# A change to a kernel

A Trainium2 kernel in raw Bass. Each change is traced through the code before it is run; then its result is given, and at the end why.

## The inputs

From the reference program:

~~~python
kernel_name = 'mk_flamingo_gated_d1_seqx_r8_68d43a'
~~~

The reference program's inputs, by name, type and shape:

~~~text
x: float32 [32, 128, 128]
ctx_1024: float32 [32, 128, 128]
g_xattn: float32 [1]
g_ffn: float32 [1]
L0_xattn_Wq: float32 [128, 128]
L0_xattn_bq: float32 [128]
L0_xattn_Wk: float32 [128, 128]
L0_xattn_bk: float32 [128]
L0_xattn_Wv: float32 [128, 128]
L0_xattn_bv: float32 [128]
L0_xattn_Wo: float32 [128, 128]
L0_xattn_bo: float32 [128]
L0_ffn_w_gate: int32 [384, 128]
L0_ffn_w_up: int32 [384, 128]
L0_ffn_w_down: int32 [128, 384]
~~~

## The kernel

This version passes the check below. Parts that the changes do not touch are left out, as marked.

~~~python
from contextlib import ExitStack
import concourse.bass as bass
from concourse import mybir
F32 = mybir.dt.float32
F32R = mybir.dt.float32r
BF16 = mybir.dt.bfloat16
I32 = mybir.dt.int32
ALU = mybir.AluOpType
ACT = mybir.ActivationFunctionType
AX = mybir.AxisListType.X
D = 128
S = 128
HD = 8
GRP = 4
HPG = 4
HEADS = GRP * HPG
ROWS = HPG * HD
NSLOT = 3
KROWS = NSLOT * ROWS
SEQ = 2
T = SEQ * S
HID_T = 3
PAIRS = HEADS // 2
VW = HD + 1
EPS = 1e-5
W_SCALE = 1.0 / 127.0
LEAD = 5
SCORE_SCALE = float(HD) ** -0.5
DMA = 16
HI = 0
LO = {"q": 2, "k": 1}
COPY = {"q": 1, "k": 2}
class Step:
    def __init__(self, i, p, blocks):
        self.i, self.p, self.blocks = i, p, blocks
        self.n = 2 * i + p
    def block(self, k):
        return 2 * self.i + (self.p + k)
    def par(self, k):
        return (self.p + k) % 2
    def half(self, k):
        return self.i + (self.p + k) // 2
    def has(self, k):
        return not isinstance(self.n, int) or 0 <= self.n + k < self.blocks
def build(nc, x, ctx_in, g_xattn, g_ffn, Wq, bq, Wk, bk, Wv, bv, Wo, bo, w_gate, w_up, w_down, out):
    NB = x.shape[0] // SEQ
# ... lines 47 to 49 left out
    with ExitStack() as stack:
        def sb(name, shape, dt=F32):
            return stack.enter_context(nc.sbuf_tensor(name, shape, dt))
        totals = {}
        def sem(name, total):
            s = stack.enter_context(nc.semaphore(name))
            totals[s] = total
            return s
        def wait(eng, s, count):
            if isinstance(count, int):
                count = min(count, totals[s])
                if count <= 0:
                    return
            eng.wait_ge(s, count)
# ... lines 64 to 68 left out
        wqT, wkT, wvT, woT = (sb(n, [D, D]) for n in ("wqT", "wkT", "wvT", "woT"))
        guT = sb("guT", [D, 2, HID_T, D])
        dnT = sb("dnT", [D, HID_T, D])
        ident = sb("ident", [D, D])
# ... lines 73 to 88 left out
        x_in = sb("x_in", [S, 2, SEQ, D])
        c_in = sb("c_in", [S, 2, SEQ, D])
# ... lines 91 to 95 left out
        xn = sb("xn", [S, SEQ, D])
        xcT = sb("xcT", [D, 2, T])
        k_new = sb("k_new", [KROWS, GRP, T], F32R)
        plain = {w: sb(f"{w}_plain", [KROWS, 2, GRP, T], F32R) for w in "qk"}
        wide = {w: sb(f"{w}_wide", [KROWS, 2, GRP, HPG, T], F32R) for w in "qk"}
        v_ones = sb("v_ones", [S, 2, SEQ, HEADS, VW])
# ... lines 102 to 109 left out
        x1 = sb("x1", [S, 2, SEQ, D])
        xn2 = sb("xn2", [S, SEQ, D])
        xn2T = sb("xn2T", [D, T])
        th = sb("th", [D, T])
        gated = sb("gated", [D, T])
        hT = sb("hT", [D, HID_T, T])
        x2 = sb("x2", [S, 2, SEQ, D])
        def bank(name):
            return stack.enter_context(nc.psum_tensor(name, [128, 512], F32))
# ... lines 119 to 121 left out
        ps_t = bank("ps_t")
        ps_g = [bank("ps_g0"), bank("ps_g1")]
        ps_m = bank("ps_m")
        ffn_bank = [ps_m, ps_g[0], ps_g[1]]
        ps_t_bf = ps_t[:, :].bitcast(BF16)
        BT = NB * SEQ
        w_attn_in = sem("w_attn_in", 4 * DMA)
        w_ffn_in = sem("w_ffn_in", 3 * DMA)
        small_in = sem("small_in", 6 * DMA)
        x_loaded = [sem(f"x_loaded{i}", NB // 2 * DMA) for i in range(2)]
        c_loaded = [sem(f"c_loaded{i}", NB // 2 * DMA) for i in range(2)]
        res_loaded = [sem(f"res_loaded{i}", NB // 2 * DMA) for i in range(2)]
        WD = HPG * DMA
# ... lines 135 to 153 left out
        av_done = sem("av_done", BT * GRP)
# ... lines 155 to 159 left out
        down_done = sem("down_done", BT)
        v_done = sem("v_done", NB)
        xc_turned = sem("xc_turned", NB)
        k_done = sem("k_done", NB)
        q_done = sem("q_done", NB)
        xn2_turned = sem("xn2_turned", NB)
# ... lines 166 to 169 left out
        v_ready = sem("v_ready", NB)
        xcT_ready = sem("xcT_ready", NB)
        hi_ready = {w: sem(f"{w}_hi_ready", NB * GRP) for w in "qk"}
        xn2T_ready = sem("xn2T_ready", NB)
        th_ready = sem("th_ready", NB * HID_T)
        max_done = sem("max_done", BT * GRP)
        max_hi = sem("max_hi", BT)
        max_split = sem("max_split", BT)
        lo_ready = {w: sem(f"{w}_lo_ready", NB * GRP) for w in "qk"}
        stats_done = [sem("stats1_done", BT), sem("stats2_done", BT)]
        mean_var_done = [sem("mean_var1_done", BT), sem("mean_var2_done", BT)]
        var_ready = [sem("var1_ready", NB), sem("var2_ready", NB)]
        gated_done = sem("gated_done", NB * HID_T)
        h_ready = sem("h_ready", NB * HID_T)
        o_inv_done = sem("o_inv_done", 2 * BT)
        o_tok_ready = sem("o_tok_ready", 2 * BT)
        x1_ready = sem("x1_ready", BT)
# ... lines 187 to 189 left out
        xn_ready = sem("xn_ready", NB)
        xn2_ready = sem("xn2_ready", NB)
        res_ready = sem("res_ready", NB)
        def run(eng, step, first, last, loop_first, loop_last):
            for n in range(first, loop_first):
                step(Step(n // 2, n % 2, NB))
            with eng.Fori(loop_first // 2, (loop_last + 1) // 2) as i:
                for p in range(2):
                    step(Step(i, p, NB))
            for n in range(loop_last + 1, last + 1):
                step(Step(n // 2, n % 2, NB))
        FIRST, LAST = -2, NB + 1
        LOOP_FIRST, LOOP_LAST = 4, NB - 3
        block = stack.enter_context(nc.Block())
        @block.sync
        def _(sp):
            def load_inputs(st, k):
                n, p = st.block(k), st.par(k)
                wait(sp, xn_ready, n - 1)
                sp.dma_start(x_in[:, p], x_v[n]).then_inc(x_loaded[p], DMA)
                wait(sp, xc_turned, n - 1)
                sp.dma_start(c_in[:, p], c_v[n]).then_inc(c_loaded[p], DMA)
            def step(st):
                n, p = st.n, st.p
                if st.has(0):
                    wait(sp, x1_ready, SEQ * (n - 1))
                    sp.dma_start(x_res[:, p], x_v[st.block(0)]).then_inc(res_loaded[p], DMA)
                if st.has(3):
                    load_inputs(st, 3)
                if st.has(-2):
                    wait(sp, x2_ready, SEQ * (n - 1))
                    sp.dma_start(out_v[st.block(-2)], x2[:, p]).then_inc(stored[p], DMA)
                if st.has(2):
                    def widen(w, src):
                        if isinstance(n, int) and n < 0:
                            wait(sp, cleared[w], n + 3)
                        for j in range(HPG):
                            sp.dma_start(wide[w][j:KROWS:HPG, p, :, j, :].bitcast(F32),
                                         src[j:KROWS:HPG].bitcast(F32)).then_inc(wide_landed[w][p], DMA)
                    def copy_slot(w, tile, landed):
                        sp.dma_start(tile[ROWS * COPY[w]:ROWS * (COPY[w] + 1)].bitcast(F32),
                                     tile[0:ROWS].bitcast(F32)).then_inc(landed, DMA)
                    wait(sp, lo_ready["k"], GRP * (n + 3))
                    copy_slot("k", k_new, k_copied)
                    wait(sp, k_copied, DMA * (n + 3))
                    widen("k", k_new[:, :, :])
                    wait(sp, lo_ready["q"], GRP * (n + 3))
                    copy_slot("q", plain["q"][:, p], plain_landed["q"][p])
                    wait(sp, b_done, 8 * (n + 1))
                    sp.dma_start(plain["k"][:, p].bitcast(F32), k_new[:, :, :].bitcast(F32)
                                 ).then_inc(plain_landed["k"][p], DMA)
                    wait(sp, plain_landed["q"][p], DMA * (st.half(2) + 1))
                    widen("q", plain["q"][:, p])
            load_inputs(Step(-1, 1, NB), 1)
            sp.dma_start(w_nat[:, 0, :], Wq).then_inc(w_attn_in, DMA)
            sp.dma_start(w_nat[:, 1, :], Wk).then_inc(w_attn_in, DMA)
            sp.dma_start(w_nat[:, 2, :], Wv).then_inc(w_attn_in, DMA)
            sp.dma_start(w_nat[:, 3, :], Wo).then_inc(w_attn_in, DMA)
            sp.dma_start(b_row[:, 0, :], bq.unsqueeze(0)).then_inc(small_in, DMA)
            sp.dma_start(b_row[:, 1, :], bk.unsqueeze(0)).then_inc(small_in, DMA)
            sp.dma_start(bv_col[:, :], bv.unsqueeze(1)).then_inc(small_in, DMA)
            sp.dma_start(bo_all[:, :], bo.partition_broadcast(D)).then_inc(small_in, DMA)
            sp.dma_start(gates[:, 0:1], g_xattn.partition_broadcast(D)).then_inc(small_in, DMA)
            sp.dma_start(gates[:, 1:2], g_ffn.partition_broadcast(D)).then_inc(small_in, DMA)
            sp.dma_start(gu_int[:, 0], w_gate.rearrange("(t p) d -> p t d", p=D)).then_inc(w_ffn_in, DMA)
            sp.dma_start(gu_int[:, 1], w_up.rearrange("(t p) d -> p t d", p=D)).then_inc(w_ffn_in, DMA)
            sp.dma_start(dn_int[:, :, :], w_down.rearrange("p (t d) -> p t d", t=HID_T)).then_inc(w_ffn_in, DMA)
            run(sp, step, FIRST, LAST, LOOP_FIRST, LOOP_LAST - 2)
            for p in range(2):
                sp.wait_ge(stored[p], NB // 2 * DMA)
        @block.gpsimd
        def _(pool):
            def normalise(which, src, dst, ready, n):
                wait(pool, var_ready[which], n + 1)
                pool.tensor_tensor(rstd[:, which, :], var_eps[:, which, :], neg_half[:, :],
                                   ALU.pow).then_inc(rstd_done[which], 1)
                wait(pool, rstd_done[which], n + 1)
                pool.tensor_tensor(dst[:, :, :], src,
                                   mean_var[:, which, :, 0].unsqueeze(2).to_broadcast([S, SEQ, D]),
                                   ALU.subtract).then_inc(centred[which], 1)
                wait(pool, centred[which], n + 1)
                pool.tensor_tensor(dst[:, :, :], dst[:, :, :],
                                   rstd[:, which, :].unsqueeze(2).to_broadcast([S, SEQ, D]),
                                   ALU.mult).then_inc(ready, 1)
            def step(st):
                n = st.n
                if st.has(2):
                    wait(pool, xc_turned, n + 2)
                    normalise(0, x_in[:, st.par(2)], xn, xn_ready, st.block(2))
                if st.has(0):
                    wait(pool, res_loaded[st.par(0)], DMA * (st.half(0) + 1))
                    pool.tensor_tensor(x_res[:, st.p], x_res[:, st.p],
                                       out_bias[:, :].unsqueeze(1).to_broadcast([S, SEQ, D]),
                                       ALU.add).then_inc(res_ready, 1)
                if st.has(-1):
                    wait(pool, xn2_turned, n - 1)
                    normalise(1, x1[:, st.par(-1)], xn2, xn2_ready, st.block(-1))
            pool.memset(ident[:, :], 0.0).then_inc(ident_set, 1)
            pool.wait_ge(ident_set, 1)
            pool.affine_select(out=ident[:, :], in_=ident[:, :], compare_op=ALU.not_equal, fill=1.0, base=0,
                               pattern=[[-1, D]], channel_multiplier=1).then_inc(ident_set, 1)
            pool.memset(neg_half[:, :], -0.5).then_inc(ident_set, 1)
            pool.wait_ge(ident_set, 3)
            pool.memset(wide["q"][:, 0].bitcast(F32), 0.0).then_inc(cleared["q"], 1)
            step(Step(-1, 0, NB))
            pool.memset(wide["q"][:, 1].bitcast(F32), 0.0).then_inc(cleared["q"], 1)
            step(Step(-1, 1, NB))
            pool.wait_ge(bias_ready, 1)
            run(pool, step, 0, LAST, LOOP_FIRST, LOOP_LAST)
        @block.vector
        def _(dve):
            def moments(which, src, m, used):
                wait(dve, used, m)
                for b in range(SEQ):
                    dve.bn_stats(stats[:, which, b, :], src[:, b, :]).then_inc(stats_done[which], 1)
                wait(dve, stats_done[which], SEQ * (m + 1))
                dve.memset(wait_word[:, :], 0.0)
                for b in range(SEQ):
                    dve.bn_aggr(mean_var[:, which, b, :], stats[:, which, b, :]).then_inc(mean_var_done[which], 1)
                wait(dve, mean_var_done[which], SEQ * (m + 1))
                dve.tensor_scalar(var_eps[:, which, :], mean_var[:, which, :, 1], EPS, None,
                                  ALU.add).then_inc(var_ready[which], 1)
            def step(st):
                n, p = st.n, st.p
                for u in range(8):
                    b, g = u // GRP, u % GRP
                    if st.has((u + LEAD) // 8):
# ... lines 317 to 322 left out
                        dve.tensor_reduce(neg_max[:, ahead % 2, ga * HPG:(ga + 1) * HPG],
                                          ps_a[:, :].rearrange("p (j k) -> p j k", j=HPG),
                                          AX, ALU.max, negate=True).then_inc(max_done, 1)
                        if ga == GRP - 1:
                            wait(dve, max_done, a + 1)
                            wait(dve, max_turned, nxt)
                            dve.tensor_copy(neg_max_bf[:, 0, :], neg_max[:, ahead % 2, :]).then_inc(max_hi, 1)
                            wait(dve, max_hi, nxt + 1)
                            dve.tensor_tensor(neg_max_bf[:, 1, :], neg_max[:, ahead % 2, :], neg_max_bf[:, 0, :],
                                              ALU.subtract).then_inc(max_split, 1)
                    if g == 3 and st.has(b - 1):
                        t = 2 * n + b - 1
                        pt, bt = st.par(b - 1), 1 - b
                        wait(dve, proj_done, t + 1)
                        wait(dve, res_ready, st.block(b - 1) + 1)
                        wait(dve, x2_ready, t - 3)
                        dve.tensor_tensor(x1[:, pt, bt, :], ps_m[:, 0:D], x_res[:, pt, bt, :],
                                          ALU.add).then_inc(x1_ready, 1)
                    if u == 3 and st.has(-1):
                        wait(dve, x1_ready, SEQ * n)
                        moments(1, x1[:, st.par(-1)], n - 1, xn2_ready)
                    if g == 1 and st.has(b - 1):
# ... lines 345 to 349 left out
                        for i in range(2):
                            dve.reciprocal(o_inv[:, i], o_v[:, :, i, :, VW * i + HD]).then_inc(o_inv_done, 1)
                        wait(dve, o_inv_done, 2 * t + 2)
                        wait(dve, otok_turned, t)
                        for i in range(2):
                            dve.tensor_tensor(tok_v[:, :, :, i, :], o_v[:, :, i, :, VW * i:VW * i + HD],
                                              o_inv[:, i].unsqueeze(3).to_broadcast([S, 2, GRP, HD]),
                                              ALU.mult).then_inc(o_tok_ready, 1)
                    if u < HID_T and st.has(-2):
                        c = HID_T * (n - 2) + u
                        wait(dve, th_ready, c + 1)
                        wait(dve, h_ready, c)
                        dve.scalar_tensor_tensor(out=gated[:, :], in0=th[:, :], scalar=1.0, in1=ffn_bank[u][:, 0:T],
                                                 op0=ALU.add, op1=ALU.mult).then_inc(gated_done, 1)
                        wait(dve, gated_done, c + 1)
                        wait(dve, down_done, SEQ * (n - 2))
                        dve.tensor_tensor(hT[:, u, :], gated[:, :], ffn_bank[u][:, T:2 * T],
                                          ALU.mult).then_inc(h_ready, 1)
                    if u == 0 and st.has(2):
                        wait(dve, x_loaded[st.par(2)], DMA * (st.half(2) + 1))
                        moments(0, x_in[:, st.par(2)], n + 2, xn_ready)
                    if u in (4, 5) and st.has(-2):
                        s = u - 4
                        wait(dve, down_done, SEQ * (n - 2) + s + 1)
                        wait(dve, stored[p], DMA * st.half(-2))
                        dve.tensor_tensor(x2[:, p, s, :], ps_m[:, 0:D], x1[:, p, s, :],
                                          ALU.add).then_inc(x2_ready, 1)
                    for w, c, src, tile, at in (("k", 1, ps_g[0], k_new, (5, 5, 6, 6)),
                                                ("q", 0, ps_g[1], plain["q"][:, p], (6, 7, 7, 7))):
                        for gg in range(GRP):
                            if at[gg] == u and st.has(2):
                                wait(dve, hi_ready[w], GRP * (n + 3))
                                dve.scalar_tensor_tensor(out=tile[ROWS * LO[w]:ROWS * (LO[w] + 1), gg, :],
                                                         in0=src[ROWS * gg:ROWS * (gg + 1), 0:T],
                                                         scalar=b_grp[:, c, gg:gg + 1],
                                                         in1=tile[0:ROWS, gg, :].bitcast(F32),
                                                         op0=ALU.add, op1=ALU.subtract).then_inc(lo_ready[w], 1)
            dve.memset(one[:, :], 1.0).then_inc(consts_set, 1)
            dve.memset(ps_o[:, :], 0.0).then_inc(consts_set, 1)
            dve.memset(v_ones[:, :, :, :, :], 1.0).then_inc(consts_set, 1)
            dve.memset(neg_max_T[:, :, :], 0.0).then_inc(consts_set, 1)
            dve.wait_ge(ident_set, 2)
            dve.tensor_copy(ident_bf[:, :], ident[:, :]).then_inc(consts_set, 1)
            dve.wait_ge(consts_set, 5)
            dve.tensor_tensor(head_sel[:, :, :], ident_bf[:, 0:HEADS].unsqueeze(2).to_broadcast([D, HEADS, D]),
                              ident_bf[:, HEADS:2 * HEADS].unsqueeze(2).to_broadcast([D, HEADS, D]),
                              ALU.add).then_inc(consts_set, 1)
            dve.wait_ge(small_in, 6 * DMA)
            for w in range(2):
# ... lines 399 to 405 left out
            for w, wT in enumerate((wqT, wkT)):
                dve.tensor_copy(wT[:, :].rearrange("p (g d j) -> p g j d", g=GRP, d=HD),
                                ps_g[0][:, D * w:D * (w + 1)].rearrange("p (g j d) -> p g j d", g=GRP, d=HD)
                                ).then_inc(attn_w_ready, 1)
            dve.tensor_copy(wvT[:, :], ps_g[0][:, 2 * D:3 * D]).then_inc(attn_w_ready, 1)
            dve.tensor_scalar(woT[:, :], ps_g[0][:, 3 * D:4 * D], tanh_x[:, :], None, ALU.mult).then_inc(attn_w_ready, 1)
            dve.tensor_copy(b_col[:, :], ps_m[:, 0:2]).then_inc(attn_w_ready, 1)
            dve.tensor_copy(b_grp[:, :, :], ps_m[0:ROWS, 2:2 + 2 * GRP].rearrange("p (w g) -> p w g", w=2)
                            ).then_inc(attn_w_ready, 1)
            dve.wait_ge(bias_summed, 1)
            dve.scalar_tensor_tensor(out=out_bias[:, :], in0=bo_all[:, :], scalar=tanh_x[:, :], in1=ps_a[:, 0:D],
                                     op0=ALU.mult, op1=ALU.add).then_inc(bias_ready, 1)
            step(Step(-1, 0, NB))
            dve.wait_ge(ffn_w_turned, 1)
            dve.tensor_scalar(dnT[:, :, :], ps_t[:, 0:HID_T * D].rearrange("p (t d) -> p t d", t=HID_T),
                              tanh_f[:, :], 0.5, ALU.mult, ALU.mult).then_inc(dn_w_ready, 1)
            dve.memset(wide["k"][:, 1].bitcast(F32), 0.0).then_inc(cleared["k"], 1)
            run(dve, step, -1, LAST, LOOP_FIRST, LOOP_LAST)
        @block.scalar
        def _(act):
            def step(st):
                n, p = st.n, st.p
                for u in range(8):
# ... lines 429 to 432 left out
                    if st.has(0):
                        wait(act, b_done, slot + 1)
                        wait(act, av_done, slot - 1)
                        act.activation(probs[:, u % 2, :], ps_b[u % 2][:, :], ACT.Exp,
                                       scale=SCORE_SCALE).then_inc(exp_done, 1)
                    if g == 0 and st.has(b - 1):
                        wait(act, av_done, GRP * (t + 1))
                        wait(act, o_turned, t)
                        act.copy(o_raw[:, :, :, :], ps_o[:, :].rearrange("p (r i q) -> p r i q", r=2, i=2)
                                 ).then_inc(o_raw_ready, 1)
                    if u < HID_T and st.has(-2):
                        c = HID_T * (n - 2) + u
                        wait(act, gu_done, c + 1)
                        wait(act, gated_done, c)
                        act.activation(th[:, :], ffn_bank[u][:, 0:T], ACT.Tanh, scale=0.5).then_inc(th_ready, 1)
                    if g == 2 and st.has(b - 1):
                        wait(act, otok_turned, t + 1)
                        wait(act, proj_done, t)
                        act.copy(oT[:, :], ps_t[:, 0:S]).then_inc(oT_ready, 1)
                    if g == 3 and st.has((b + 1) // SEQ):
                        wait(act, max_turned, seq + 2)
                        wait(act, b_done, GRP * seq)
                        act.copy(neg_max_T[0:2 * HEADS, 1 - b, :], ps_t_bf[0:2 * HEADS, 0:S]).then_inc(max_T_ready, 1)
                    if u == 3 and st.has(1):
                        wait(act, v_done, n + 2)
                        wait(act, av_done, 8 * n)
                        act.copy(v_ones[:, st.par(1), :, :, 0:HD],
                                 ps_g[0][:, 0:T].rearrange("p (b h d) -> p b h d", b=SEQ, h=HEADS)
                                 ).then_inc(v_ready, 1)
                    if u == 3 and st.has(2):
                        wait(act, xc_turned, n + 3)
                        wait(act, v_done, n + 2)
                        wait(act, q_done, n + 2)
                        act.copy(xcT[:, :, :], ps_g[1][:, :].rearrange("p (w t) -> p w t", w=2)).then_inc(xcT_ready, 1)
                    if u == 4 and st.has(2):
                        wait(act, k_done, n + 3)
                        wait(act, a_done, 8 * (n + 1))
                        wait(act, wide_landed["k"][st.par(1)], WD * (st.half(1) + 1))
                        wait(act, plain_landed["k"][st.par(1)], DMA * (st.half(1) + 1))
                        for gg in range(GRP):
                            rows = slice(ROWS * gg, ROWS * (gg + 1))
                            act.activation(k_new[0:ROWS, gg, :], ps_g[0][rows, 0:T], ACT.Identity,
                                           bias=b_col[rows, 1:2]).then_inc(hi_ready["k"], 1)
                    if u == 5 and st.has(2):
                        wait(act, q_done, n + 3)
                        wait(act, a_done, 8 * (n + 1))
                        for gg in range(GRP):
                            rows = slice(ROWS * gg, ROWS * (gg + 1))
                            act.activation(plain["q"][0:ROWS, p, gg, :], ps_g[1][rows, 0:T], ACT.Identity,
                                           bias=b_col[rows, 0:1]).then_inc(hi_ready["q"], 1)
                    if u == 6 and st.has(-1):
                        wait(act, xn2_turned, n)
                        wait(act, gu_done, HID_T * (n - 1))
                        act.copy(xn2T[:, :], ps_m[:, 0:T]).then_inc(xn2T_ready, 1)
            act.wait_ge(small_in, 6 * DMA)
            act.activation(tanh_x[:, :], gates[:, 0:1], ACT.Tanh).then_inc(tanh_ready, 1)
            act.activation(tanh_f[:, :], gates[:, 1:2], ACT.Tanh).then_inc(tanh_ready, 1)
            act.wait_ge(w_ffn_in, 3 * DMA)
            act.activation(gu_nat[:, :, :, :], gu_int[:, :, :, :], ACT.Copy, scale=W_SCALE).then_inc(ffn_w_f32, 1)
            act.activation(dn_nat[:, :, :], dn_int[:, :, :], ACT.Copy, scale=W_SCALE).then_inc(ffn_w_f32, 1)
            act.wait_ge(consts_set, 6)
            act.wait_ge(attn_w_ready, 6)
# ... lines 495 to 501 left out
        def _(pe):
            def values(n, b, g, par):
                seq = SEQ * n + b
                wait(pe, exp_done, GRP * seq + g + 1)
                if g == 0:
                    wait(pe, o_raw_ready, seq)
                    wait(pe, v_ready, n + 1)
                for jj in range(2):
                    pair = 2 * g + jj
# ... lines 511 to 515 left out
            def step(st):
                n, p = st.n, st.p
                for u in range(8):
# ... lines 519 to 534 left out
                    if st.has(0):
                        if u == 0:
                            wait(pe, plain_landed["k"][p], DMA * (st.half(0) + 1))
                            wait(pe, wide_landed["q"][p], WD * (st.half(0) + 1))
                        wait(pe, exp_done, slot - 1)
                        pe.matmul(ps_b[u % 2][:, :], plain["k"][:, p, g, b * S:(b + 1) * S],
# ... lines 541 to 543 left out
                        for j in range(HPG):
                            mm = pe.matmul(ps_b[u % 2][:, S * j:S * (j + 1)], head_sel[:, HPG * g + j, :],
                                           neg_max_T[:, b, :], start=False, stop=(j == HPG - 1),
                                           skip_group_check=True)
                        mm.then_inc(b_done, 1)
                    if u == 0 and st.has(-1):
                        values(n - 1, 1, GRP - 1, st.par(-1))
                    elif u > 0 and st.has(0):
                        values(n, (u - 1) // GRP, (u - 1) % GRP, p)
                    if g == 1 and st.has(b - 1):
                        wait(pe, o_raw_ready, t + 1)
                        wait(pe, max_T_ready, seq + 1)
                        for r in range(2):
                            for i in range(2):
                                mm = pe.transpose(ps_t[:, (2 * r + i) * S:(2 * r + i + 1) * S], o_raw[:, r, i, :],
                                                  ident[:, :])
                        mm.then_inc(o_turned, 1)
                    if g == 2 and st.has(b - 1):
                        wait(pe, o_tok_ready, 2 * (t + 1))
                        pe.transpose(ps_t[:, 0:S], o_tok[:, :], ident[:, :]).then_inc(otok_turned, 1)
                    if g == 3 and st.has((b + 1) // SEQ):
                        wait(pe, max_split, seq + 2)
                        wait(pe, oT_ready, t + 1)
                        wait(pe, max_T_ready, seq + 1)
                        pe.transpose(ps_t_bf[0:2 * HEADS, 0:S],
                                     neg_max_bf[:, :, :].rearrange("p w h -> p (w h)"),
                                     ident_bf[:, :]).then_inc(max_turned, 1)
                    if u < HID_T and st.has(-2):
                        c = HID_T * (n - 2) + u
                        wait(pe, xn2T_ready, n - 1)
                        if u == 0:
                            wait(pe, x1_ready, SEQ * n - 1)
                        else:
                            wait(pe, lo_ready["kq"[u - 1]], GRP * (n + 2))
                        for w in range(2):
                            mm = pe.matmul(ffn_bank[u][:, T * w:T * (w + 1)], guT[:, w, u, :], xn2T[:, :],
                                           start=True, stop=True)
                        mm.then_inc(gu_done, 1)
                    if g == 3 and st.has(b - 1):
                        wait(pe, oT_ready, t + 1)
                        wait(pe, x1_ready, t)
                        if b == 0:
                            wait(pe, h_ready, HID_T * (n - 2) + 1)
                        else:
                            wait(pe, xn2T_ready, n)
                        pe.matmul(ps_m[:, 0:D], oT[:, :], woT[:, :], start=True, stop=True).then_inc(proj_done, 1)
                    if u == 3 and st.has(1):
                        wait(pe, xcT_ready, n + 2)
                        wait(pe, lo_ready["k"], GRP * (n + 2))
                        wait(pe, h_ready, HID_T * (n - 2) + 2)
                        for s in range(SEQ):
                            mm = pe.matmul(ps_g[0][:, D * s:D * (s + 1)], xcT[:, 1, S * s:S * (s + 1)], wvT[:, :],
                                           start=True, stop=True)
                        mm.then_inc(v_done, 1)
                    if u == 3 and st.has(2):
                        wait(pe, xn_ready, n + 3)
                        wait(pe, c_loaded[st.par(2)], DMA * (st.half(2) + 1))
                        wait(pe, lo_ready["q"], GRP * (n + 2))
                        wait(pe, h_ready, HID_T * (n - 1))
                        for s in range(SEQ):
                            pe.transpose(ps_g[1][:, S * s:S * (s + 1)], xn[:, s, :], ident[:, :])
                            mm = pe.transpose(ps_g[1][:, T + S * s:T + S * (s + 1)], c_in[:, st.par(2), s, :],
                                              ident[:, :])
                        mm.then_inc(xc_turned, 1)
                    if u in (4, 5) and st.has(-2):
                        s = u - 4
                        wait(pe, h_ready, HID_T * (n - 1))
                        wait(pe, x1_ready, SEQ * n)
                        wait(pe, x2_ready, SEQ * (n - 2) + s)
                        for c in range(HID_T):
                            mm = pe.matmul(ps_m[:, 0:D], hT[:, c, S * s:S * (s + 1)], dnT[:, c, :],
                                           start=(c == 0), stop=(c == HID_T - 1))
                        mm.then_inc(down_done, 1)
                    if u == 4 and st.has(2):
                        wait(pe, xcT_ready, n + 3)
                        wait(pe, v_ready, n + 2)
                        pe.matmul(ps_g[0][:, 0:T], wkT[:, :], xcT[:, 1, :], start=True, stop=True).then_inc(k_done, 1)
                    if u == 5 and st.has(2):
                        wait(pe, xcT_ready, n + 3)
                        pe.matmul(ps_g[1][:, 0:T], wqT[:, :], xcT[:, 0, :], start=True, stop=True).then_inc(q_done, 1)
                    if u == 6 and st.has(-1):
                        wait(pe, xn2_ready, n)
                        wait(pe, x1_ready, SEQ * n)
                        wait(pe, x2_ready, SEQ * (n - 1))
                        for s in range(SEQ):
                            mm = pe.transpose(ps_m[:, S * s:S * (s + 1)], xn2[:, s, :], ident[:, :])
                        mm.then_inc(xn2_turned, 1)
            pe.wait_ge(ident_set, 2)
            pe.wait_ge(w_attn_in, 4 * DMA)
# ... lines 633 to 636 left out
            for w in range(2):
                pe.matmul(ps_m[:, w:w + 1], b_row_p[0:1, w, :], one[0:1, 0:1], start=True, stop=True)
                for g in range(GRP):
                    at = 2 + GRP * w + g
                    mm = pe.matmul(ps_m[0:ROWS, at:at + 1], b_row_p[0:1, w, ROWS * g:ROWS * (g + 1)],
                                   one[0:1, 0:1], start=True, stop=True)
            mm.then_inc(attn_w_turned, 1)
            pe.wait_ge(attn_w_ready, 6)
            pe.matmul(ps_a[:, 0:D], bv_wide[:, :], woT[:, :], start=True, stop=True).then_inc(bias_summed, 1)
            step(Step(-1, 0, NB))
            pe.wait_ge(ffn_w_f32, 2)
            for t in range(HID_T):
                for w in range(2):
                    pe.transpose(ps_b[w][:, D * t:D * (t + 1)], gu_nat[:, w, t, :], ident[:, :])
                mm = pe.transpose(ps_t[:, D * t:D * (t + 1)], dn_nat[:, t, :], ident[:, :])
            mm.then_inc(ffn_w_turned, 1)
            pe.wait_ge(bias_ready, 1)
            pe.wait_ge(dn_w_ready, 1)
# ... lines 655 to 657 left out
INPUTS = ["x", "ctx_1024", "g_xattn", "g_ffn", "L0_xattn_Wq", "L0_xattn_bq", "L0_xattn_Wk", "L0_xattn_bk",
          "L0_xattn_Wv", "L0_xattn_bv", "L0_xattn_Wo", "L0_xattn_bo", "L0_ffn_w_gate", "L0_ffn_w_up",
          "L0_ffn_w_down"]
def kernel(**inputs):
# ... lines 662 to 666 left out
    for name in INPUTS:
        a = np.ascontiguousarray(inputs[name])
        arrays[f"in_{name}"] = a
        args.append(nc.dram_tensor(f"in_{name}", a.shape, mybir.dt.from_np(a.dtype), kind="ExternalInput").ap())
    shape = arrays["in_x"].shape
    out = nc.dram_tensor("out_x", shape, F32, kind="ExternalOutput").ap()
# ... lines 673 to 676 left out
~~~

## The check

Each version is built for the chip and then run in the instruction-level simulator with its race detector on. The run must end, and the outputs must be finite and agree with the reference within bounds. A version can fail by a data race, a semaphore race, a deadlock, NaN or inf, wrong values, a read of memory that it has not written, or a refusal by the build. The simulator fills memory that was never written with NaN and refuses most reads of bytes that still belong to an earlier tile.

## Change 1, to the kernel above

~~~diff
--- before.py
+++ after.py
@@ -110,8 +110,9 @@
         x1 = sb("x1", [S, 2, SEQ, D])
         xn2 = sb("xn2", [S, SEQ, D])
         xn2T = sb("xn2T", [D, T])
-        th = sb("th", [D, T])
-        gated = sb("gated", [D, T])
+        th = sb("th", [D, HID_T, T])
+        up = sb("up", [D, HID_T, T])
+        gated = sb("gated", [D, HID_T, T])
         hT = sb("hT", [D, HID_T, T])
         x2 = sb("x2", [S, 2, SEQ, D])
         def bank(name):
@@ -122,7 +123,7 @@
         ps_t = bank("ps_t")
         ps_g = [bank("ps_g0"), bank("ps_g1")]
         ps_m = bank("ps_m")
-        ffn_bank = [ps_m, ps_g[0], ps_g[1]]
+        ffn_bank = [ps_m, ps_g[1], ps_m]
         ps_t_bf = ps_t[:, :].bitcast(BF16)
         BT = NB * SEQ
         w_attn_in = sem("w_attn_in", 4 * DMA)
@@ -172,6 +173,7 @@
         hi_ready = {w: sem(f"{w}_hi_ready", NB * GRP) for w in "qk"}
         xn2T_ready = sem("xn2T_ready", NB)
         th_ready = sem("th_ready", NB * HID_T)
+        up_ready = sem("up_ready", NB * HID_T)
         max_done = sem("max_done", BT * GRP)
         max_hi = sem("max_hi", BT)
         max_split = sem("max_split", BT)
@@ -180,7 +182,6 @@
         mean_var_done = [sem("mean_var1_done", BT), sem("mean_var2_done", BT)]
         var_ready = [sem("var1_ready", NB), sem("var2_ready", NB)]
         gated_done = sem("gated_done", NB * HID_T)
-        h_ready = sem("h_ready", NB * HID_T)
         o_inv_done = sem("o_inv_done", 2 * BT)
         o_tok_ready = sem("o_tok_ready", 2 * BT)
         x1_ready = sem("x1_ready", BT)
@@ -190,6 +191,7 @@
         xn_ready = sem("xn_ready", NB)
         xn2_ready = sem("xn2_ready", NB)
         res_ready = sem("res_ready", NB)
+        h_ready = sem("h_ready", NB * HID_T)
         def run(eng, step, first, last, loop_first, loop_last):
             for n in range(first, loop_first):
                 step(Step(n // 2, n % 2, NB))
@@ -273,17 +275,24 @@
                                    ALU.mult).then_inc(ready, 1)
             def step(st):
                 n = st.n
-                if st.has(2):
-                    wait(pool, xc_turned, n + 2)
-                    normalise(0, x_in[:, st.par(2)], xn, xn_ready, st.block(2))
+                if st.has(-2):
+                    for c in range(HID_T):
+                        at = HID_T * (n - 2) + c
+                        wait(pool, up_ready, at + 1)
+                        wait(pool, gated_done, at + 1)
+                        wait(pool, down_done, SEQ * (n - 2))
+                        pool.tensor_tensor(hT[:, c, :], gated[:, c, :], up[:, c, :], ALU.mult).then_inc(h_ready, 1)
+                if st.has(-1):
+                    wait(pool, xn2_turned, n - 1)
+                    normalise(1, x1[:, st.par(-1)], xn2, xn2_ready, st.block(-1))
                 if st.has(0):
                     wait(pool, res_loaded[st.par(0)], DMA * (st.half(0) + 1))
                     pool.tensor_tensor(x_res[:, st.p], x_res[:, st.p],
                                        out_bias[:, :].unsqueeze(1).to_broadcast([S, SEQ, D]),
                                        ALU.add).then_inc(res_ready, 1)
-                if st.has(-1):
-                    wait(pool, xn2_turned, n - 1)
-                    normalise(1, x1[:, st.par(-1)], xn2, xn2_ready, st.block(-1))
+                if st.has(3):
+                    wait(pool, xc_turned, n + 3)
+                    normalise(0, x_in[:, st.par(3)], xn, xn_ready, st.block(3))
             pool.memset(ident[:, :], 0.0).then_inc(ident_set, 1)
             pool.wait_ge(ident_set, 1)
             pool.affine_select(out=ident[:, :], in_=ident[:, :], compare_op=ALU.not_equal, fill=1.0, base=0,
@@ -291,11 +300,12 @@
             pool.memset(neg_half[:, :], -0.5).then_inc(ident_set, 1)
             pool.wait_ge(ident_set, 3)
             pool.memset(wide["q"][:, 0].bitcast(F32), 0.0).then_inc(cleared["q"], 1)
+            normalise(0, x_in[:, 0], xn, xn_ready, 0)
             step(Step(-1, 0, NB))
             pool.memset(wide["q"][:, 1].bitcast(F32), 0.0).then_inc(cleared["q"], 1)
             step(Step(-1, 1, NB))
             pool.wait_ge(bias_ready, 1)
-            run(pool, step, 0, LAST, LOOP_FIRST, LOOP_LAST)
+            run(pool, step, 0, LAST, LOOP_FIRST, LOOP_LAST - 2)
         @block.vector
         def _(dve):
             def moments(which, src, m, used):
@@ -330,6 +340,16 @@
                             wait(dve, max_hi, nxt + 1)
                             dve.tensor_tensor(neg_max_bf[:, 1, :], neg_max[:, ahead % 2, :], neg_max_bf[:, 0, :],
                                               ALU.subtract).then_inc(max_split, 1)
+                    if u < HID_T and st.has(-2):
+                        c = HID_T * (n - 2) + u
+                        wait(dve, th_ready, c + 1)
+                        wait(dve, h_ready, c - 2)
+                        dve.scalar_tensor_tensor(out=gated[:, u, :], in0=th[:, u, :], scalar=1.0,
+                                                 in1=ffn_bank[u][:, 0:T], op0=ALU.add,
+                                                 op1=ALU.mult).then_inc(gated_done, 1)
+                    if u == 2 and st.has(3):
+                        wait(dve, x_loaded[st.par(3)], DMA * (st.half(3) + 1))
+                        moments(0, x_in[:, st.par(3)], n + 3, xn_ready)
                     if g == 3 and st.has(b - 1):
                         t = 2 * n + b - 1
                         pt, bt = st.par(b - 1), 1 - b
@@ -355,27 +375,14 @@
                             dve.tensor_tensor(tok_v[:, :, :, i, :], o_v[:, :, i, :, VW * i:VW * i + HD],
                                               o_inv[:, i].unsqueeze(3).to_broadcast([S, 2, GRP, HD]),
                                               ALU.mult).then_inc(o_tok_ready, 1)
-                    if u < HID_T and st.has(-2):
-                        c = HID_T * (n - 2) + u
-                        wait(dve, th_ready, c + 1)
-                        wait(dve, h_ready, c)
-                        dve.scalar_tensor_tensor(out=gated[:, :], in0=th[:, :], scalar=1.0, in1=ffn_bank[u][:, 0:T],
-                                                 op0=ALU.add, op1=ALU.mult).then_inc(gated_done, 1)
-                        wait(dve, gated_done, c + 1)
-                        wait(dve, down_done, SEQ * (n - 2))
-                        dve.tensor_tensor(hT[:, u, :], gated[:, :], ffn_bank[u][:, T:2 * T],
-                                          ALU.mult).then_inc(h_ready, 1)
-                    if u == 0 and st.has(2):
-                        wait(dve, x_loaded[st.par(2)], DMA * (st.half(2) + 1))
-                        moments(0, x_in[:, st.par(2)], n + 2, xn_ready)
                     if u in (4, 5) and st.has(-2):
                         s = u - 4
                         wait(dve, down_done, SEQ * (n - 2) + s + 1)
                         wait(dve, stored[p], DMA * st.half(-2))
                         dve.tensor_tensor(x2[:, p, s, :], ps_m[:, 0:D], x1[:, p, s, :],
                                           ALU.add).then_inc(x2_ready, 1)
-                    for w, c, src, tile, at in (("k", 1, ps_g[0], k_new, (5, 5, 6, 6)),
-                                                ("q", 0, ps_g[1], plain["q"][:, p], (6, 7, 7, 7))):
+                    for w, c, src, tile, at in (("k", 1, ps_g[1], k_new, (4, 5, 5, 6)),
+                                                ("q", 0, ps_g[0], plain["q"][:, p], (6, 6, 7, 7))):
                         for gg in range(GRP):
                             if at[gg] == u and st.has(2):
                                 wait(dve, hi_ready[w], GRP * (n + 3))
@@ -415,12 +422,14 @@
             dve.wait_ge(bias_summed, 1)
             dve.scalar_tensor_tensor(out=out_bias[:, :], in0=bo_all[:, :], scalar=tanh_x[:, :], in1=ps_a[:, 0:D],
                                      op0=ALU.mult, op1=ALU.add).then_inc(bias_ready, 1)
+            dve.wait_ge(x_loaded[0], DMA)
+            moments(0, x_in[:, 0], 0, xn_ready)
             step(Step(-1, 0, NB))
             dve.wait_ge(ffn_w_turned, 1)
             dve.tensor_scalar(dnT[:, :, :], ps_t[:, 0:HID_T * D].rearrange("p (t d) -> p t d", t=HID_T),
                               tanh_f[:, :], 0.5, ALU.mult, ALU.mult).then_inc(dn_w_ready, 1)
             dve.memset(wide["k"][:, 1].bitcast(F32), 0.0).then_inc(cleared["k"], 1)
-            run(dve, step, -1, LAST, LOOP_FIRST, LOOP_LAST)
+            run(dve, step, -1, LAST, LOOP_FIRST, LOOP_LAST - 2)
         @block.scalar
         def _(act):
             def step(st):
@@ -440,11 +449,24 @@
                         wait(act, o_turned, t)
                         act.copy(o_raw[:, :, :, :], ps_o[:, :].rearrange("p (r i q) -> p r i q", r=2, i=2)
                                  ).then_inc(o_raw_ready, 1)
+                    if u == 0 and st.has(1):
+                        wait(act, v_done, n + 2)
+                        wait(act, av_done, 8 * n)
+                        act.copy(v_ones[:, st.par(1), :, :, 0:HD],
+                                 ps_g[0][:, 0:T].rearrange("p (b h d) -> p b h d", b=SEQ, h=HEADS)
+                                 ).then_inc(v_ready, 1)
+                    if u == 2 and st.has(2):
+                        wait(act, xc_turned, n + 3)
+                        wait(act, v_done, n + 2)
+                        wait(act, q_done, n + 2)
+                        act.copy(xcT[:, :, :], ps_g[0][:, :].rearrange("p (w t) -> p w t", w=2)).then_inc(xcT_ready, 1)
                     if u < HID_T and st.has(-2):
                         c = HID_T * (n - 2) + u
                         wait(act, gu_done, c + 1)
-                        wait(act, gated_done, c)
-                        act.activation(th[:, :], ffn_bank[u][:, 0:T], ACT.Tanh, scale=0.5).then_inc(th_ready, 1)
+                        wait(act, gated_done, c - 2)
+                        act.activation(th[:, u, :], ffn_bank[u][:, 0:T], ACT.Tanh, scale=0.5).then_inc(th_ready, 1)
+                        wait(act, h_ready, c - 2)
+                        act.copy(up[:, u, :], ffn_bank[u][:, T:2 * T]).then_inc(up_ready, 1)
                     if g == 2 and st.has(b - 1):
                         wait(act, otok_turned, t + 1)
                         wait(act, proj_done, t)
@@ -453,32 +475,21 @@
                         wait(act, max_turned, seq + 2)
                         wait(act, b_done, GRP * seq)
                         act.copy(neg_max_T[0:2 * HEADS, 1 - b, :], ps_t_bf[0:2 * HEADS, 0:S]).then_inc(max_T_ready, 1)
-                    if u == 3 and st.has(1):
-                        wait(act, v_done, n + 2)
-                        wait(act, av_done, 8 * n)
-                        act.copy(v_ones[:, st.par(1), :, :, 0:HD],
-                                 ps_g[0][:, 0:T].rearrange("p (b h d) -> p b h d", b=SEQ, h=HEADS)
-                                 ).then_inc(v_ready, 1)
                     if u == 3 and st.has(2):
-                        wait(act, xc_turned, n + 3)
-                        wait(act, v_done, n + 2)
-                        wait(act, q_done, n + 2)
-                        act.copy(xcT[:, :, :], ps_g[1][:, :].rearrange("p (w t) -> p w t", w=2)).then_inc(xcT_ready, 1)
-                    if u == 4 and st.has(2):
                         wait(act, k_done, n + 3)
                         wait(act, a_done, 8 * (n + 1))
                         wait(act, wide_landed["k"][st.par(1)], WD * (st.half(1) + 1))
                         wait(act, plain_landed["k"][st.par(1)], DMA * (st.half(1) + 1))
                         for gg in range(GRP):
                             rows = slice(ROWS * gg, ROWS * (gg + 1))
-                            act.activation(k_new[0:ROWS, gg, :], ps_g[0][rows, 0:T], ACT.Identity,
+                            act.activation(k_new[0:ROWS, gg, :], ps_g[1][rows, 0:T], ACT.Identity,
                                            bias=b_col[rows, 1:2]).then_inc(hi_ready["k"], 1)
-                    if u == 5 and st.has(2):
+                    if u == 4 and st.has(2):
                         wait(act, q_done, n + 3)
                         wait(act, a_done, 8 * (n + 1))
                         for gg in range(GRP):
                             rows = slice(ROWS * gg, ROWS * (gg + 1))
-                            act.activation(plain["q"][0:ROWS, p, gg, :], ps_g[1][rows, 0:T], ACT.Identity,
+                            act.activation(plain["q"][0:ROWS, p, gg, :], ps_g[0][rows, 0:T], ACT.Identity,
                                            bias=b_col[rows, 0:1]).then_inc(hi_ready["q"], 1)
                     if u == 6 and st.has(-1):
                         wait(act, xn2_turned, n)
@@ -568,43 +579,55 @@
                         pe.transpose(ps_t_bf[0:2 * HEADS, 0:S],
                                      neg_max_bf[:, :, :].rearrange("p w h -> p (w h)"),
                                      ident_bf[:, :]).then_inc(max_turned, 1)
+                    if u == 0 and st.has(1):
+                        wait(pe, xcT_ready, n + 2)
+                        wait(pe, lo_ready["q"], GRP * (n + 2))
+                        for s in range(SEQ):
+                            mm = pe.matmul(ps_g[0][:, D * s:D * (s + 1)], xcT[:, 1, S * s:S * (s + 1)], wvT[:, :],
+                                           start=True, stop=True)
+                        mm.then_inc(v_done, 1)
                     if u < HID_T and st.has(-2):
                         c = HID_T * (n - 2) + u
                         wait(pe, xn2T_ready, n - 1)
                         if u == 0:
                             wait(pe, x1_ready, SEQ * n - 1)
+                        elif u == 1:
+                            wait(pe, lo_ready["k"], GRP * (n + 2))
                         else:
-                            wait(pe, lo_ready["kq"[u - 1]], GRP * (n + 2))
+                            wait(pe, gated_done, c - 1)
+                            wait(pe, up_ready, c - 1)
                         for w in range(2):
                             mm = pe.matmul(ffn_bank[u][:, T * w:T * (w + 1)], guT[:, w, u, :], xn2T[:, :],
                                            start=True, stop=True)
                         mm.then_inc(gu_done, 1)
+                    if u == 1 and st.has(2):
+                        wait(pe, xn_ready, n + 3)
+                        wait(pe, c_loaded[st.par(2)], DMA * (st.half(2) + 1))
+                        wait(pe, v_ready, n + 2)
+                        wait(pe, lo_ready["q"], GRP * (n + 2))
+                        for s in range(SEQ):
+                            pe.transpose(ps_g[0][:, S * s:S * (s + 1)], xn[:, s, :], ident[:, :])
+                            mm = pe.transpose(ps_g[0][:, T + S * s:T + S * (s + 1)], c_in[:, st.par(2), s, :],
+                                              ident[:, :])
+                        mm.then_inc(xc_turned, 1)
+                    if u == 3 and st.has(2):
+                        wait(pe, xcT_ready, n + 3)
+                        wait(pe, gated_done, HID_T * (n - 2) + 2)
+                        wait(pe, up_ready, HID_T * (n - 2) + 2)
+                        wait(pe, lo_ready["k"], GRP * (n + 2))
+                        pe.matmul(ps_g[1][:, 0:T], wkT[:, :], xcT[:, 1, :], start=True, stop=True).then_inc(k_done, 1)
+                    if u == 4 and st.has(2):
+                        wait(pe, xcT_ready, n + 3)
+                        pe.matmul(ps_g[0][:, 0:T], wqT[:, :], xcT[:, 0, :], start=True, stop=True).then_inc(q_done, 1)
                     if g == 3 and st.has(b - 1):
                         wait(pe, oT_ready, t + 1)
                         wait(pe, x1_ready, t)
                         if b == 0:
-                            wait(pe, h_ready, HID_T * (n - 2) + 1)
+                            wait(pe, gated_done, HID_T * (n - 1))
+                            wait(pe, up_ready, HID_T * (n - 1))
                         else:
                             wait(pe, xn2T_ready, n)
                         pe.matmul(ps_m[:, 0:D], oT[:, :], woT[:, :], start=True, stop=True).then_inc(proj_done, 1)
-                    if u == 3 and st.has(1):
-                        wait(pe, xcT_ready, n + 2)
-                        wait(pe, lo_ready["k"], GRP * (n + 2))
-                        wait(pe, h_ready, HID_T * (n - 2) + 2)
-                        for s in range(SEQ):
-                            mm = pe.matmul(ps_g[0][:, D * s:D * (s + 1)], xcT[:, 1, S * s:S * (s + 1)], wvT[:, :],
-                                           start=True, stop=True)
-                        mm.then_inc(v_done, 1)
-                    if u == 3 and st.has(2):
-                        wait(pe, xn_ready, n + 3)
-                        wait(pe, c_loaded[st.par(2)], DMA * (st.half(2) + 1))
-                        wait(pe, lo_ready["q"], GRP * (n + 2))
-                        wait(pe, h_ready, HID_T * (n - 1))
-                        for s in range(SEQ):
-                            pe.transpose(ps_g[1][:, S * s:S * (s + 1)], xn[:, s, :], ident[:, :])
-                            mm = pe.transpose(ps_g[1][:, T + S * s:T + S * (s + 1)], c_in[:, st.par(2), s, :],
-                                              ident[:, :])
-                        mm.then_inc(xc_turned, 1)
                     if u in (4, 5) and st.has(-2):
                         s = u - 4
                         wait(pe, h_ready, HID_T * (n - 1))
@@ -614,13 +637,6 @@
                             mm = pe.matmul(ps_m[:, 0:D], hT[:, c, S * s:S * (s + 1)], dnT[:, c, :],
                                            start=(c == 0), stop=(c == HID_T - 1))
                         mm.then_inc(down_done, 1)
-                    if u == 4 and st.has(2):
-                        wait(pe, xcT_ready, n + 3)
-                        wait(pe, v_ready, n + 2)
-                        pe.matmul(ps_g[0][:, 0:T], wkT[:, :], xcT[:, 1, :], start=True, stop=True).then_inc(k_done, 1)
-                    if u == 5 and st.has(2):
-                        wait(pe, xcT_ready, n + 3)
-                        pe.matmul(ps_g[1][:, 0:T], wqT[:, :], xcT[:, 0, :], start=True, stop=True).then_inc(q_done, 1)
                     if u == 6 and st.has(-1):
                         wait(pe, xn2_ready, n)
                         wait(pe, x1_ready, SEQ * n)
~~~

### Trace

1. Hunks in order.
- `th`, `gated` become [D, HID_T, T]; new `up` of the same shape.
- `ffn_bank` becomes [ps_m, ps_g[1], ps_m].
- New semaphore `up_ready`; `h_ready` is declared later, same total.
- Pool step: new hT multiply; order is now hT, normalise(1), residual add, normalise(0) of block n+3; prologue normalise of block 0; shorter loop.
- DVE: `gated[:, u]` moves up with wait `h_ready, c - 2`; moments(0) of block n+3 at u==2; hT multiply removed; the k low part reads ps_g[1], the q low part ps_g[0]; prologue moments; shorter loop.
- ACT: v copy at u==0; xcT copy from ps_g[0] at u==2; `th[:, u]`; new `up` copy; k high part at u==3, q high part at u==4.
- PE: v at u==0, xc transposes at u==1, k at u==3, q at u==4; new waits on `gated_done` and `up_ready`.

The deciding lines of kernel, step and values are partly left out; only printed lines are used.

2. FFN bank readers. Step n=2, u=0, c=0: PE writes ps_m[:, 0:256] and [:, 256:512], then `gu_done`=1. ACT runs Tanh on `ffn_bank[u][:, 0:T]`, giving `th_ready`=1. It then passes `wait(act, h_ready, c - 2)` (count -2, no wait emitted) and runs `act.copy(up[:, u, :], ffn_bank[u][:, T:2 * T])`. DVE waits `th_ready, c + 1` and `h_ready, c - 2`, then reads `in1=ffn_bank[u][:, 0:T]`.

Is the DVE read ordered against the ACT copy? DVE has no wait on `up_ready`. ACT waits only for `gated_done, c - 2`, an increment three chunks old. Both instructions are released by the end of the Tanh. They read disjoint columns of one 2 KiB bank on all 128 partitions.

The Trainium skill, "PSUM — Partial Sum Buffer", states that two engines on one bank and quadrant at once raise a collision, a ScalarE read with a VectorE read included, even at disjoint columns. In the old code the Tanh was ACT's only read and both DVE reads followed `th_ready`. This pair is new and unordered: a bank conflict.

Middle trip n=5, u=1, c=10, ps_g[1]: ACT waits `gated_done` 8 and `h_ready` 8; DVE waits `th_ready` 11 and `h_ready` 8. The gap is the same. Last trip n=NB+1, u=2: the same again, on ps_m.

3. Do steps -2 to 1 fail earlier? Prologue: DVE waits `x_loaded[0]` 16, met by `load_inputs(Step(-1, 1, NB), 1)`: block 2·(-1)+1+1=0, parity 0. moments gives `var_ready[0]`=1. Pool's normalise needs `neg_half`, covered by `ident_set` 3, and gives `xn_ready`=1.

Step -2: SP loads block 1 with waits of count 0. DVE at u=2 waits `x_loaded[1]` at half(3) = -1+1 = 0, so 16, then `xn_ready` 1. PE at u=1 waits `xn_ready` 1 and `c_loaded[0]` 16, giving `xc_turned`=1. Pool waits `xc_turned` 1 and normalises block 1 into `xn`, whose reader for block 0 has finished. SP step -1 loads block 2 into slot 0 after `xn_ready` 1 and `xc_turned` 1. No cycle here.

The first transposes into ps_g[0] need the weight copies finished; `pe.wait_ge(attn_w_ready, 6)` covers that.

4. ps_g[0] in step n. The v matmul at u=0 waits `lo_ready["q"]` 4(n+2), which closes the previous step's DVE reads; those followed `hi_ready["q"]`. The ACT v copy waits `v_done` n+2. The transposes wait `v_ready` n+2. The xcT copy waits `xc_turned` n+3. The q matmul waits `xcT_ready` n+3. The q high parts wait `q_done` n+3, and the low parts wait for all four via `hi_ready` 4(n+3). With n=0: waits 8, 2, 2, 3, 3, 3, 12. The chain is complete.

`xcT` overwrite: it waits `v_done` n+2 and `q_done` n+2. The k matmul precedes the q matmul on PE, and the Trainium skill, "TensorE: Matmul & The Clock Gate", says matmuls end in program order, so k's read is covered.

5. ps_g[1]. The u=1 FFN matmul waits `lo_ready["k"]` 4(n+2), clipped by `min` in the tail. The k matmul waits `gated_done` and `up_ready` at 3(n-2)+2, which is c+1 for u=1 (n=2: both 2). Both readers are done before the write.

6. ps_m. At u=0 the wait `x1_ready` 2n-1 covers the previous step's u=7 projection read, and `xn2T_ready` n-1 covers the ACT copy. At u=2, c=2 for n=2: `gated_done` 1 and `up_ready` 1 close chunk 0. The u=3 projection waits 3(n-1)=3 on both, closing chunk 2. The down matmuls keep `h_ready` 3(n-1), `x1_ready` 2n and `x2_ready`. Each writer is fenced.

7. SBUF reuse of the new tiles. `th[:, u]` was last read by gated chunk c-3, whose increment is number c-2: matches the ACT wait. `up[:, u]` and `gated[:, u]` were last read by pool chunk c-3, increment c-2 of `h_ready`: matches both. `hT[:, c]` waits `down_done` 2(n-2), the previous block's matmuls. Pool's three operands are SBUF, so the engine is legal, and each is written before its read via `up_ready` and `gated_done` at+1. Growth is 2+3+2 KiB per partition; the total cannot be formed from the printed lines.

8. Deadlock in step 2? Pool first needs `gated_done` up to 3. DVE u=2 issues gated before moments(0, block 5), which waits `xn_ready` 5, given at the end of pool step 1. That needed `xc_turned` 4 from PE step 1 u=1. DVE u=3 moments(1, block 1) waits `xn2_ready` 1, from pool step 1. Pool normalise(1) in step 2 needs that `var_ready[1]`=2. PE u=4 needs `h_ready` 3, issued earlier by pool.

ACT u=0 waits `av_done` 8n and `v_done` n+2, both from PE u=0, whose values call needs an exp from the previous step. PE u=1 needs `v_ready`, already issued. ACT u=3 waits `k_done` after `max_turned`; PE issues that transpose first, then k. SP step n waits `xn_ready` n+2, from pool step n-1. No cycle appears.

9. Loop bounds. With `has(3)` always true inside the loop, the last loop step must satisfy n+3 ≤ NB-1. `LOOP_LAST - 2` = NB-5 gives block NB-2, and the unrolled step NB-4 takes block NB-1. `xn_ready` totals 1 + (NB-1) = NB, matching its declaration.

10. Weighing. Counts, slot reuse and writer fences all hold, and no cycle was found. One fault remains: the ACT `up` copy and the DVE gated read share a bank with no edge, on every chunk from step 2 on. The missing order exists on every schedule, and both start at the end of the same Tanh. Both are reads of disjoint bytes, so the forecast depends on the detector applying the bank rule to reads; the check lists bank conflicts among races. The expected first failure is a bank conflict on ps_m at n=2, u=0.

Verdict before the run: it fails with a data race (chance of passing: 22 in 100).

### Result

The version failed with a data race.

~~~text
PsumBankConflict: PSUM bank conflict (core 0): DVE READ(ps_m) and the earlier Activation READ(ps_m) both use PSUM bank 7, partitions 0-31, and nothing orders them: the earlier instruction is Activation instruction #78 and engine DVE is only synchronized with Activation instructions through #77.
Prior Instruction I-2079 : ACT TensorCopy out=[dt.float32@up_set:[[768, 128], [1, 256]]] in=[dt.float32@ps_m_set+256:[[512, 128], [1, 256]]]  update:S[up_ready]++1
Current Instruction I-954 : DVE TensorScalarPtr wait:S[th_ready]>=1 out=[dt.float32@gated_set:[[768, 128], [1, 256]]] in=[dt.float32@th_set:[[768, 128], [1, 256]], 1, dt.float32@ps_m_set:[[512, 128], [1, 256]]] op0=AluOpType.add reverse0=False op1=AluOpType.mult reverse1=False apply_transpose=False is_tensor_scalar_addr=False is_scalar_tensor_tensor=True is_tensor_tensor_scan=False negate_second_output=False  update:S[gated_done]++1
~~~

## Trying a fix

Step 2 of the trace found it: ACT #78 is the `up` copy on `ps_m` columns 256 on; DVE waits `th_ready` 1, which covers ACT only through #77. The gated read needs `up_ready` c+1 as well. One added wait covers `ps_m` and `ps_g[1]`.

~~~diff
--- before.py
+++ after.py
@@ -344,4 +344,5 @@
                         c = HID_T * (n - 2) + u
                         wait(dve, th_ready, c + 1)
+                        wait(dve, up_ready, c + 1)
                         wait(dve, h_ready, c - 2)
                         dve.scalar_tensor_tensor(out=gated[:, u, :], in0=th[:, u, :], scalar=1.0,
~~~

With `up_ready` c+1 awaited, ACT has finished both reads of the FFN bank before DVE reads it, for all three chunks. No new cycle should follow: the copy is next after the Tanh on ACT and waits only for `h_ready` c-2, which DVE already awaits there. `up_ready` keeps its total. The remaining risk is a second fault hidden behind the first, in the reordered `ps_g` work or in a left-out line. Chance of passing: 82 in 100.

The patched version passed the check.

The pass confirms that one DVE wait removes the conflict in the simulator; the patched version was not run on a chip. It cures the fault. It gives up only the overlap of the ACT `up` copy with the DVE gated read, and that overlap was the fault. A wait for `gated_done` c+1 on ACT before the copy, untried, would order the pair the other way.

## Why change 1 failed

The rule that decides is in the message and in the Trainium skill, "PSUM — Partial Sum Buffer": two engines may not use one bank and quadrant at once, reads against reads included. Before the change the Tanh was ACT's only read of the FFN result, and both DVE reads came after `th_ready`. On a chip the unordered pair could collide: that page reports error 1004 and mostly wrong data for colliding readers.

The trace in hindsight. The forecast was right, and step 2 decided it. Two side remarks are false, and neither bears on the verdict. Step 8 says that the `xn_ready` n+2 that SP step n waits for comes from pool step n-1; pool step m brings `xn_ready` to m+4, so n+2 comes from pool step n-2 (for SP step -1, from the prologue normalise). Step 10 says that the check lists bank conflicts among races; the printed check names data races and semaphore races and does not mention bank conflicts. The result settles step 10's doubt: the detector applies the bank rule to two reads at disjoint columns. No second fault showed. The patched version adds only one DVE wait, so its pass agrees with the conclusions of steps 3 to 9 in the simulator and says nothing about the chip. Step 8's claim on `max_turned` rests on `seq`, whose definition in the ACT and PE steps is left out; `values` prints its own `seq`, but its `av_done` increment is left out.

To carry over. When a change adds an engine's access to a PSUM bank that another engine also uses, check that the two accesses are ordered, one way or the other, by a wait that covers whichever of the two comes first and not only an earlier one of the same engine. Disjoint columns and read-only access do not exempt a pair in one bank and quadrant; different banks or different quadrants do.
